# A change to a kernel

A Trainium2 kernel in Tile for eight cores. Each change is traced through the code before it is run; then its result is given, and at the end why.

## The inputs

From the reference program:

~~~python
kernel_name = 'mk_adaln_d1_jaxref_r8_0e0a1a'
~~~

The reference program's inputs, by name, type and shape, before any split over the cores:

~~~text
L0_attn_hidden_states: bfloat16 [32, 256, 128]
L0_attn_w_q: bfloat16 [32, 128]
L0_attn_w_k: bfloat16 [32, 128]
L0_attn_w_v: bfloat16 [32, 128]
L0_attn_w_o: bfloat16 [128, 32]
L0_attn_gate: bfloat16 [1]
L0_attn_memory: bfloat16 [32, 32]
L0_attn_memory_norm: bfloat16 [32]
L0_ffn_w_gate: bfloat16 [8, 128]
L0_ffn_W1: bfloat16 [8, 128, 512]
L0_ffn_b1: bfloat16 [8, 512]
L0_ffn_W2: bfloat16 [8, 512, 128]
L0_ffn_b2: bfloat16 [8, 128]
L0_c: bfloat16 [32, 128]
L0_wmod: bfloat16 [128, 768]
~~~

## The kernel

This version passes the check below. Lines that stand in the diff are not repeated here, as marked.

~~~python
# ... lines 1 to 4 stand in the diff
from concourse.replica_groups import get_dma_mask_from_physical, logical_to_physical_core_id
F32 = mybir.dt.float32
BF = mybir.dt.bfloat16
ALU = mybir.AluOpType
ACTF = mybir.ActivationFunctionType
AX = mybir.AxisListType
POOL = mybir.EngineType.Pool
SP = mybir.EngineType.SP
P = 128
LN_EPS = 1e-5
EPS = 1e-6
E = 8
def input_shard_spec():
    ax = ("core_a", "core_b", "hbm")
    return {"L0_attn_hidden_states": (ax, None, None), "L0_c": (ax, None)}
def route_to_root(arm):
    rank = arm.logical % 8
    base = arm.logical - rank
    phys = [logical_to_physical_core_id(base + r, arm.node_id_4) for r in range(8)]
    masks = [get_dma_mask_from_physical(p, phys[0]) for p in phys]
    root = PhysicalAddress.from_phys(phys[0], node_id=arm.node_id_4)
    return rank, root, masks[rank], sum(bin(m).count("1") for m in masks)
def kernel(tc, ins, outs):
    nc = tc.nc
    out = outs[0]
    x_d = ins["L0_attn_hidden_states"]
    with (
        tc.sbuf_pool(name="const", bufs=1) as cp,
        tc.sbuf_pool(name="work", bufs=2) as wp,
        tc.sbuf_pool(name="gel", bufs=8) as gp,
# ... lines 35 to 40 stand in the diff
            if not wide:
                return pf.tile(shape, dtype, name=name, tag="f")
# ... lines 43 to 50 stand in the diff
        wmod = cp.tile([P, 768], BF, name="wmod")
        c_sb = cp.tile([4, P], BF, name="c_sb")
        ident = cp.tile([P, P], BF, name="ident")
        mask = cp.tile([P, 2, 64], BF, name="mask")
        mem32 = cp.tile([32, 33], BF, name="mem32")
        wo4 = cp.tile([P, 4, 32], BF, name="wo4")
        gate_bc = cp.tile([P, 1], BF, name="gate_bc")
        wg_sb = cp.tile([E, P], BF, name="wg_sb")
        b1_sb = cp.tile([E, 512], BF, name="b1_sb")
        b2_sb = cp.tile([E, P], BF, name="b2_sb")
        w1 = cp.tile([P, E, 512], BF, name="w1")
        w2 = cp.tile([P, E, 4, P], BF, name="w2")
        for b in range(2):
            nc.sync.dma_start(out=x_sb[0][:, b], in_=xv[:, b])
# ... lines 65 to 70 stand in the diff
        nc.sync.dma_start(out=x_sb[1][:], in_=xv[:, 2:4])
        nc.sync.dma_start(out=wo4[:], in_=ins["L0_attn_w_o"][:, :].unsqueeze(1).to_broadcast([P, 4, 32]))
        nc.sync.dma_start(out=wg_sb[:], in_=ins["L0_ffn_w_gate"][:, :])
        nc.sync.dma_start(out=b1_sb[:], in_=ins["L0_ffn_b1"][:, :])
        nc.sync.dma_start(out=b2_sb[:], in_=ins["L0_ffn_b2"][:, :])
        for lo, hi in ((0, 1), (1, 2), (2, 4), (4, 8)):
            nc.sync.dma_start(out=w1[:, lo:hi], in_=ins["L0_ffn_W1"][lo:hi].rearrange("e d h -> d e h"))
            nc.sync.dma_start(out=w2[:, lo:hi], in_=ins["L0_ffn_W2"][lo:hi].rearrange("e (p c) d -> p e c d", c=4))
        nc.vector.memset(ident[:], 1.0)
        nc.gpsimd.affine_select(out=ident[:], in_=ident[:], compare_op=ALU.is_equal, fill=0.0, base=0,
# ... lines 81 to 87 stand in the diff
        bmask = cp.tile([P, 4, P], BF, name="bmask")
        nc.vector.memset(bmask[:], 0.0)
        for g in range(4):
            nc.vector.memset(bmask[32 * g:32 * g + 32, g, :], 1.0)
        ones32 = cp.tile([32, 32], BF, name="ones32")
        nc.vector.memset(ones32[:], 1.0)
        am = [cp.tile([P, 2, 4, 2, 64], BF, name=f"am{ph}") for ph in range(2)]
        v1 = [cp.tile([P, 2, 2, 33], BF, name=f"v1{ph}") for ph in range(2)]
        for ph in range(2):
            nc.vector.memset(v1[ph][:, :, :, 32:33], 1.0)
        wog = cp.tile([P, 4, 2, P], BF, name="wog")
        nc.vector.memset(wog[:], 0.0)
        def stats(mv, src, lo, hi):
            st = wp.tile([P, 4, 6], F32, name="st")
            for g in range(lo, hi):
                nc.vector.bn_stats(out=st[:, g], in_=src(g))
            for g in range(lo, hi):
                nc.vector.bn_aggr(out=mv[:, g], in_=st[:, g])
        def rsqrt(rs, mv, lo, hi):
            ve = wp.tile([P, 4], F32, name="ve")
            nc.vector.tensor_scalar_add(ve[:, lo:hi], mv[:, lo:hi, 1], LN_EPS)
            nc.gpsimd.tensor_tensor(out=rs[:, lo:hi], in0=ve[:, lo:hi], in1=mhalf[:, lo:hi], op=ALU.pow)
        def moments(name):
            return cp.tile([P, 4, 2], F32, name="mv" + name), cp.tile([P, 4], F32, name="rs" + name)
        def x_tile(ph):
            return lambda g: x_sb[ph][:, g // 2, (g % 2) * P:(g % 2 + 1) * P]
        def normalize(eng, dst, src, mv, rs, g):
            eng.tensor_scalar(out=dst[:, g], in0=src(g), scalar1=mv[:, g, 0:1], scalar2=rs[:, g:g + 1],
                              op0=ALU.subtract, op1=ALU.mult)
        def transposes(n, bb, name, wide):
            t_ps = ps([P, 2, P], BF, name, wide)
            for j in range(2):
                nc.tensor.transpose(t_ps[:, j], n[:, 2 * bb + j], ident[:])
            return t_ps
        def modulate(h, t_ps, ph, i, bb, act):
            b = 2 * ph + bb
            dst, src = h[:, bb], t_ps[:]
            if i == 0:
                dst = dst.rearrange("d a q -> d (a q)").rearrange("d (h j q) -> d j h q", h=2, j=2)
                src = src.rearrange("d j (h q) -> d j h q", h=2)
            if act:
                nc.scalar.activation(out=dst, in_=src, func=ACTF.Identity, scale=modT[:, i + 1, b:b + 1], bias=modT[:, i, b:b + 1])
            else:
                nc.vector.tensor_scalar(out=dst, in0=src, scalar1=modT[:, i + 1, b:b + 1], scalar2=modT[:, i, b:b + 1],
                                        op0=ALU.mult, op1=ALU.add)
        def scores(pr, wide):
            qs, qB, ks = pr
            a = []
            for hk, hq in ((0, 0), (0, 1), (1, 1)):
                t = ps([P, 4, 64], F32, "a", wide)
# ... lines 138 to 152 stand in the diff
            for g in range(4):
                for hh in range(2):
                    nc.tensor.matmul(mn[:, 1, g], lhsT=am[ph][:, hh, g], rhs=v1[ph][:, hh, g // 2], start=hh == 0, stop=hh == 1)
            return mn
        def combine(mn):
            dn = wp.tile([P, 2, 4], F32, name="dn")
            nc.vector.tensor_scalar_max(dn[:], mn[:, :, :, 32], EPS)
            rd = wp.tile([P, 2, 4], F32, name="rd")
            nc.vector.reciprocal(rd[:], dn[:])
            cmb = wp.tile([P, 4, 2, 32], BF, name="cmb")
            nc.vector.tensor_tensor(out=cmb[:].rearrange("p g t e -> p t g e"), in0=mn[:, :, :, 0:32],
                                    in1=rd[:].unsqueeze(3).to_broadcast([P, 2, 4, 32]), op=ALU.mult)
            return cmb
        def residual_start(ph, wide):
            x2 = []
            for bb in range(2):
                x2_ps = ps([P, 2, P], F32, "x2", wide)
# ... lines 170 to 187 stand in the diff
            for g in range(4):
# ... lines 189 to 223 stand in the diff
            kp = ps([P, 2, P], F32, "kp")
            for bb in range(2):
                for g in (2 * bb, 2 * bb + 1):
                    nc.tensor.matmul(qp[32 * g:32 * g + 32], lhsT=wT[:, 0:32], rhs=h[:, g // 2, :, g % 2],
                                     start=True, stop=True, tile_position=(0, 32 * g))
                nc.tensor.matmul(kp[64 * bb:64 * bb + 64], lhsT=wT[:, 32:96], rhs=h[:, bb],
                                 start=True, stop=True, tile_position=(0, 64 * bb))
            vp = ps([P, 2, 2, 32], F32, "vp")
            for bb in range(2):
                for hh in range(2):
                    nc.tensor.matmul(vp[:, hh, bb], lhsT=h[:, bb, hh].rearrange("d j q -> d (j q)"), rhs=wT[:, 96:128],
                                     start=True, stop=True)
            yield
            qe = wp.tile([P, P], F32, name="qe")
            nc.vector.tensor_scalar_min(qe[:], qp[:], 0.0)
            ke = wp.tile([P, 2, P], F32, name="ke")
            nc.scalar.activation(out=ke[:], in_=kp[:], func=ACTF.Relu, scale=-1.0)
            nc.scalar.activation(out=qe[:], in_=qe[:], func=ACTF.Exp)
            nc.scalar.activation(out=ke[:], in_=ke[:], func=ACTF.Exp, scale=-1.0)
            yield
            qs = cp.tile([P, P], BF, name=f"qs{ph}")
            nc.vector.scalar_tensor_tensor(out=qs[:], in0=qp[:], scalar=0.0, in1=qe[:], op0=ALU.max, op1=ALU.add)
            qB = cp.tile([P, 4, P], BF, name=f"qB{ph}")
            qeng = nc.gpsimd if ph else nc.vector
            qeng.tensor_tensor(out=qB[:], in0=qs[:].unsqueeze(1).to_broadcast([P, 4, P]), in1=bmask[:], op=ALU.mult)
            ks = cp.tile([P, 2, P], BF, name=f"ks{ph}")
            for hh in range(2):
                nc.vector.scalar_tensor_tensor(out=ks[:, hh], in0=kp[:, hh], scalar=0.0, in1=ke[:, hh], op0=ALU.max, op1=ALU.add)
            yield
            nc.vector.tensor_scalar_mul(v1[ph][:, :, :, 0:32], vp[:], gl[:])
            yield qs, qB, ks
        x2f = lambda x2: (lambda g: x2[g // 2][:, g % 2])
        cT_ps = ps([P, 4], F32, "cT_ps")
        nc.tensor.matmul(cT_ps[:], lhsT=c_sb[:], rhs=ident[0:4, 0:4], start=True, stop=True)
        ns_ps = ps([32, 1], F32, "ns_ps")
        nc.tensor.matmul(ns_ps[:], lhsT=ones32[:], rhs=mem32[:, 32:33], start=True, stop=True)
        mvA, rsA = moments("A")
        stats(mvA, x_tile(0), 0, 2)
        rsqrt(rsA, mvA, 0, 2)
        hc = cp.tile([P, 4], F32, name="hc")
# ... lines 264 to 271 stand in the diff
        nc.vector.scalar_tensor_tensor(out=silT[:], in0=th_c[:], scalar=1.0, in1=hc[:], op0=ALU.add, op1=ALU.mult)
        modT_ps = ps([P, 5, 4], F32, "modT_ps")
        for i, j in enumerate((0, 1, 3, 4, 2)):
            nc.tensor.matmul(modT_ps[:, i], lhsT=wmod[:, j * P:(j + 1) * P], rhs=silT[:], start=True, stop=True)
        n1A = wp.tile([P, 4, P], BF, name="n1")
        for g in range(2):
            normalize(nc.vector, n1A, x_tile(0), mvA, rsA, g)
        tA0 = transposes(n1A, 0, "hT_ps", True)
        wT_ps = ps([P, 96], BF, "wT_ps")
        nc.tensor.transpose(wT_ps[:], wst[:], ident[0:96, 0:96])
        modT = cp.tile([P, 4, 4], F32, name="modT")
        nc.vector.tensor_copy(out=modT[:, 0::2], in_=modT_ps[:, 0:4:2])
# ... lines 284 to 433 stand in the diff
                              pid=root.pnc, routing_id=root.rid, dma_engine_mask=mask_)
                if rank == 0:
# ... lines 436 to 470 stand in the diff
            for k in range(n):
                gelu(k)
                if k >= 1:
# ... lines 474 to 480 stand in the diff
~~~

## The check

Each version is built for the chip and then run in the instruction-level simulator with its race detector on. The run must end, and the outputs must be finite and agree with the reference within bounds. A version can fail by a data race, a semaphore race, a deadlock, NaN or inf, wrong values, a read of memory that it has not written, or a refusal by the build. The simulator fills memory that was never written with NaN and refuses most reads of bytes that still belong to an earlier tile. Tile gives a tile its slot at its first write; tiles of one tag take their slots in the order in which the code first writes them, while other ready work may be reordered; a deadlock over slots is found when the kernel is built. The race detector takes semaphore waits and drains, with what follows from them, as order. Queue order serves between TensorE's matmuls and transposes, except in the row-tile case below; on another engine it does not order a compute instruction's write after an earlier compute instruction's read, whatever the distance. It also counts as data races, when nothing orders them, two engines on one PSUM bank and 32-partition quadrant, reads included; two matmuls from different row tiles of one tiling mode into one bank and quadrant; and two Pool instructions in which different Q7 cores both read or both write the same 16 partitions, the cores being counted from each operand's start partition. A wait on an engine's compute instruction covers its earlier compute instructions. Most reads of SBUF or PSUM bytes last written under another tensor's name are refused, padding included.

## Change 1, to the kernel above

~~~diff
--- before.py
+++ after.py
@@ -1,4 +1,3 @@
-from contextlib import ExitStack
 from concourse import bass, mybir
 from concourse.libnrt import PhysicalAddress
 from concourse.masks import make_identity
@@ -35,6 +34,7 @@
         tc.psum_pool(name="pl1", bufs=3) as pl1,
         tc.psum_pool(name="py", bufs=2) as py,
         tc.psum_pool(name="pf", bufs=3) as pf,
+        tc.manual_schedule(),
     ):
         turn = [0]
         def ps(shape, dtype, name, wide=True):
@@ -43,8 +43,6 @@
             pool, tag = [(pf, "f"), (pl1, "hp"), (py, "yp"), (pf, "f"), (pl1, "hp"), (py, "yp"), (pf, "f"), (pl1, "hp")][turn[0] % 8]
             turn[0] += 1
             return pool.tile(shape, dtype, name=name, tag=tag)
-        front = ExitStack()
-        front.enter_context(tc.manual_schedule())
         xv = x_d[:, :, :].rearrange("b (p j) d -> p b (j d)", j=2)
         x_sb = [cp.tile([P, 2, 256], BF, name=f"x_sb{ph}") for ph in range(2)]
         wst = cp.tile([96, P], BF, name="wst")
@@ -65,6 +63,7 @@
         nc.scalar.dma_start(out=c_sb[:], in_=ins["L0_c"][:, :])
         nc.scalar.dma_start(out=wmod[:], in_=ins["L0_wmod"][:, :])
         nc.scalar.preload_act_table(ACTF.Exp)
+        nc.scalar.dma_start(out=gate_bc[:], in_=ins["L0_attn_gate"][:].unsqueeze(0).to_broadcast([P, 1]))
         nc.sync.dma_start(out=wst[0:32], in_=ins["L0_attn_w_q"][:, :])
         nc.sync.dma_start(out=wst[32:64], in_=ins["L0_attn_w_k"][:, :])
         nc.sync.dma_start(out=wst[64:96], in_=ins["L0_attn_w_v"][:, :])
@@ -81,7 +80,6 @@
                                 pattern=[[-1, P]], channel_multiplier=1)
         nc.gpsimd.dma_start(out=mem32[:, 32:33], in_=ins["L0_attn_memory_norm"][:].unsqueeze(1))
         nc.gpsimd.dma_start(out=mem32[:, 0:32], in_=ins["L0_attn_memory"][:, :])
-        nc.gpsimd.dma_start(out=gate_bc[:], in_=ins["L0_attn_gate"][:].unsqueeze(0).to_broadcast([P, 1]))
         nc.vector.memset(mask[:], 1.0)
         mhalf = cp.tile([P, 4], F32, name="mhalf")
         nc.vector.memset(mhalf[:], -0.5)
@@ -138,15 +136,15 @@
                 nc.tensor.matmul(t[:], lhsT=ks[:, hk], rhs=qB[:, :, 64 * hq:64 * hq + 64], start=True, stop=True)
                 a.append(t)
             return a
-        def masked(ph, a, act):
+        def masked(ph, a, eng):
             mb = mask[:].unsqueeze(1).to_broadcast([P, 2, 2, 64])
             for k, (hk, hq) in enumerate(((0, 0), (1, 1))):
                 nc.vector.tensor_tensor(out=am[ph][:, hk, :, hq].rearrange("p (b j) q -> p b j q", b=2),
                                         in0=a[2 * k][:].rearrange("p (b j) q -> p b j q", b=2), in1=mb, op=ALU.mult)
-            if act:
+            if eng is nc.scalar:
                 nc.scalar.copy(out=am[ph][:, 0, :, 1], in_=a[1][:])
             else:
-                nc.vector.tensor_copy(out=am[ph][:, 0, :, 1], in_=a[1][:])
+                eng.tensor_copy(out=am[ph][:, 0, :, 1], in_=a[1][:])
         def readout(ph, pr, wide):
             mn = ps([P, 2, 4, 33], F32, "mn", wide)
             nc.tensor.matmul(mn[:, 0], lhsT=pr[0][:], rhs=memB[:], start=True, stop=True)
@@ -170,18 +168,24 @@
                 nc.tensor.matmul(x2_ps[:], lhsT=ident[:], rhs=x_sb[ph][:, bb], start=True, stop=False)
                 x2.append(x2_ps)
             return x2
-        def residual(ph, cmb, x2, wide):
-            ct = wp.tile([P, 2, P], BF, name="ct")
+        def residual_T(cmb, wide):
             ct_ps = ps([P, 2, P], BF, "ct_ps", wide)
             for bb in range(2):
                 nc.tensor.transpose(ct_ps[:, bb], cmb[:, 2 * bb:2 * bb + 2].rearrange("p j t e -> p (j t e)"), ident[:])
+            return ct_ps
+        def residual_copy(ct_ps):
+            ct = wp.tile([P, 2, P], BF, name="ct")
             nc.vector.tensor_copy(out=ct[:], in_=ct_ps[:])
+            return ct
+        def residual(ph, ct, x2):
             for bb in range(2):
                 nc.tensor.matmul(x2[bb][:], lhsT=ct[:, bb], rhs=wog[:, 2 * ph + bb], start=False, stop=True)
-        def router(h2, wide):
+        def logits(h2, wide):
             lg_ps = ps([P, 4, E], F32, "lg_ps", wide)
             for g in range(4):
-                nc.tensor.matmul(lg_ps[:, g], lhsT=h2[:, g // 2, g % 2], rhs=wgT[:], start=True, stop=True)
+                nc.tensor.matmul(lg_ps[:, g], lhsT=h2[:, g // 2, g % 2], rhs=st["wgT"][:], start=True, stop=True)
+            return lg_ps
+        def router(lg_ps):
             lg = wp.tile([P, 4, E], F32, name="lg")
             nc.vector.tensor_copy(out=lg[:], in_=lg_ps[:])
             t8 = wp.tile([P, 4, 8], F32, name="t8")
@@ -189,35 +193,45 @@
                 nc.vector.max(out=t8[:, g], in_=lg[:, g])
             dl = wp.tile([P, 4, E], F32, name="dl")
             nc.vector.tensor_tensor(out=dl[:], in0=lg[:], in1=t8[:, :, 0:1].to_broadcast([P, 4, E]), op=ALU.subtract)
-            er = wp.tile([P, 4, E], F32, name="er")
+            cw = wp.tile([P, 4, E], F32, name="cw")
+            nc.vector.tensor_tensor(out=cw[:], in0=lg[:], in1=t8[:, :, 1:2].to_broadcast([P, 4, E]), op=ALU.is_ge)
+            yield
             th = wp.tile([P, 4, E], F32, name="th")
             nc.scalar.activation(out=th[:], in_=dl[:], func=ACTF.Tanh, scale=0.5)
+            yield
             nc.vector.tensor_scalar(out=th[:], in0=th[:], scalar1=-0.5, scalar2=0.5, op0=ALU.mult, op1=ALU.add)
+            er = wp.tile([P, 4, E], F32, name="er")
             nc.vector.reciprocal(er[:], th[:])
             nc.vector.tensor_scalar_add(er[:], er[:], -1.0)
-            cw = wp.tile([P, 4, E], F32, name="cw")
-            nc.vector.tensor_tensor(out=cw[:], in0=lg[:], in1=t8[:, :, 1:2].to_broadcast([P, 4, E]), op=ALU.is_ge)
+            yield
             se = wp.tile([P, 4], F32, name="se")
             nc.vector.reduce_sum(out=se[:], in_=er[:], axis=AX.X)
+            nc.vector.tensor_tensor(out=cw[:], in0=cw[:], in1=er[:], op=ALU.mult)
             ri = wp.tile([P, 4], F32, name="ri")
             nc.vector.reciprocal(ri[:], se[:])
-            nc.vector.tensor_tensor(out=cw[:], in0=cw[:], in1=er[:], op=ALU.mult)
             nc.vector.tensor_tensor(out=cw[:], in0=cw[:], in1=ri[:].unsqueeze(2).to_broadcast([P, 4, E]), op=ALU.mult)
-            return cw
-        def bias_start(cw):
             cwb = wp.tile([P, 4, E], BF, name="cwb")
-            nc.vector.tensor_copy(out=cwb[:], in_=cw[:])
+            nc.gpsimd.tensor_copy(out=cwb[:], in_=cw[:])
+            yield cw, cwb
+        def bias_T(cwb):
             cwT_ps = ps([E, 4, P], BF, "cwT_ps", False)
             for g in range(4):
                 nc.tensor.transpose(cwT_ps[:, g], cwb[:, g], ident[:])
+            return cwT_ps
+        def bias_copy(cwT_ps):
             cwT = wp.tile([E, 4, P], BF, name="cwT")
             nc.vector.tensor_copy(out=cwT[:], in_=cwT_ps[:])
+            return cwT
+        def bias_mm(cwT):
             bb_ps = ps([P, 4, P], F32, "bb_ps", False)
             for g in range(4):
                 nc.tensor.matmul(bb_ps[:, g], lhsT=cwT[:, g], rhs=b2_sb[:], start=True, stop=True)
-            acc = wp.tile([P, 4, P], F32, name="acc")
-            nc.vector.tensor_copy(out=acc[:], in_=bb_ps[:])
-            return acc
+            return bb_ps
+        def bias_fold(bb_ps, ph, x2s):
+            t = wp.tile([P, 2, 2, P], F32, name="gbb")
+            gv = gb[:, 2 * ph:2 * ph + 2].unsqueeze(2).to_broadcast([P, 2, 2, P])
+            nc.vector.tensor_tensor(out=t[:], in0=bb_ps[:].rearrange("p (b j) d -> p b j d", b=2), in1=gv, op=ALU.mult)
+            nc.gpsimd.tensor_tensor(out=x2s[:], in0=x2s[:], in1=t[:], op=ALU.add)
         def project(ph, hs):
             h = hs[:].rearrange("d b a q -> d b (a q)").rearrange("d b (h j q) -> d b h j q", h=2, j=2)
             qp = ps([P, P], F32, "qp")
@@ -264,8 +278,6 @@
         nc.vector.tensor_scalar_mul(hc[:], cT_ps[:], 0.5)
         th_c = cp.tile([P, 4], F32, name="th_c")
         nc.scalar.activation(out=th_c[:], in_=hc[:], func=ACTF.Tanh)
-        tg = cp.tile([P, 1], F32, name="tg")
-        nc.scalar.activation(out=tg[:], in_=gate_bc[:], func=ACTF.Tanh, scale=0.5)
         stats(mvA, x_tile(0), 2, 4)
         rsqrt(rsA, mvA, 2, 4)
         silT = cp.tile([P, 4], BF, name="silT")
@@ -284,150 +296,212 @@
         nc.vector.tensor_scalar_add(modT[:, 1::2], modT_ps[:, 1:4:2], 1.0)
         hA = wp.tile([P, 2, 2, P], BF, name="hT")
         modulate(hA, tA0, 0, 0, 0, True)
+        wT = cp.tile([P, P], BF, name="wT")
+        nc.vector.tensor_copy(out=wT[:, 0:64], in_=wT_ps[:, 0:64])
         for g in range(2, 4):
             normalize(nc.vector, n1A, x_tile(0), mvA, rsA, g)
         tA1 = transposes(n1A, 1, "hT_ps", True)
-        sg = cp.tile([P, 1], F32, name="sg")
-        nc.vector.tensor_scalar(out=sg[:], in0=tg[:], scalar1=0.5, scalar2=0.5, op0=ALU.mult, op1=ALU.add)
-        wT = cp.tile([P, P], BF, name="wT")
-        nc.vector.tensor_copy(out=wT[:, 0:64], in_=wT_ps[:, 0:64])
         nc.vector.tensor_copy(out=wT[:, 64:128], in_=wT_ps[:, 32:96])
         modulate(hA, tA1, 0, 0, 1, False)
+        tg = cp.tile([P, 1], F32, name="tg")
+        nc.scalar.activation(out=tg[:], in_=gate_bc[:], func=ACTF.Tanh, scale=0.5)
         gaa = cp.tile([P, 4], F32, name="gaa")
         nc.scalar.activation(out=gaa[:], in_=modT_ps[:, 4], func=ACTF.Abs, scale=2.0)
+        gas = cp.tile([P, 4], F32, name="gas")
+        nc.vector.tensor_scalar(out=gas[:], in0=modT_ps[:, 4], scalar1=0.0, scalar2=-0.5, op0=ALU.is_ge, op1=ALU.add)
+        rep32 = cp.tile([32, 4, 32], BF, name="rep32")
+        nc.gpsimd.tensor_copy(out=rep32[:], in_=ident[0:32, 0:32].unsqueeze(1).to_broadcast([32, 4, 32]))
+        gl = cp.tile([P, 1], F32, name="gl")
+        nc.gpsimd.tensor_scalar(out=gl[:], in0=tg[:], scalar1=-0.5, scalar2=0.5, op0=ALU.mult, op1=ALU.add)
+        sg = cp.tile([P, 1], F32, name="sg")
+        nc.gpsimd.tensor_scalar(out=sg[:], in0=tg[:], scalar1=0.5, scalar2=0.5, op0=ALU.mult, op1=ALU.add)
+        gaT = cp.tile([P, 4], F32, name="gaT")
+        nc.vector.scalar_tensor_tensor(out=gaT[:], in0=gaa[:], scalar=0.5, in1=gas[:], op0=ALU.max, op1=ALU.mult)
+        gm = cp.tile([32, 1], F32, name="gm")
+        nc.vector.scalar_tensor_tensor(out=gm[:], in0=ns_ps[:], scalar=EPS, in1=sg[0:32], op0=ALU.is_ge, op1=ALU.mult)
+        nc.gpsimd.tensor_scalar_mul(mem32[:, 0:32], mem32[:, 0:32], gm[:])
         nc.gpsimd.affine_select(out=mask[:], in_=mask[:], compare_op=ALU.is_ge, fill=0.0, base=63,
                                 pattern=[[1, 2], [1, 64]], channel_multiplier=-1)
         nc.gpsimd.affine_select(out=mask[0:64], in_=mask[0:64], compare_op=ALU.is_ge, fill=0.0, base=0,
                                 pattern=[[0, 2], [1, 64]], channel_multiplier=-1)
-        for ph in range(2):
-            nc.gpsimd.memset(am[ph][:, 1, :, 0], 0.0)
         pA = project(0, hA)
         next(pA)
-        gl = cp.tile([P, 1], F32, name="gl")
-        nc.vector.tensor_scalar(out=gl[:], in0=tg[:], scalar1=-0.5, scalar2=0.5, op0=ALU.mult, op1=ALU.add)
-        gm = cp.tile([32, 1], F32, name="gm")
-        nc.vector.scalar_tensor_tensor(out=gm[:], in0=ns_ps[:], scalar=EPS, in1=sg[0:32], op0=ALU.is_ge, op1=ALU.mult)
-        gas = cp.tile([P, 4], F32, name="gas")
-        nc.vector.tensor_scalar(out=gas[:], in0=modT_ps[:, 4], scalar1=0.0, scalar2=-0.5, op0=ALU.is_ge, op1=ALU.add)
-        nc.vector.tensor_scalar_mul(mem32[:, 0:32], mem32[:, 0:32], gm[:])
-        gaT = cp.tile([P, 4], F32, name="gaT")
-        nc.vector.scalar_tensor_tensor(out=gaT[:], in0=gaa[:], scalar=0.5, in1=gas[:], op0=ALU.max, op1=ALU.mult)
-        rep32 = cp.tile([32, 4, 32], BF, name="rep32")
-        nc.vector.tensor_copy(out=rep32[:], in_=ident[0:32, 0:32].unsqueeze(1).to_broadcast([32, 4, 32]))
         woG = cp.tile([P, 4, P], BF, name="woG")
-        def scale_wo(b):
-            nc.scalar.activation(out=woG[:, b], in_=wo4[:].rearrange("p r e -> p (r e)"), func=ACTF.Identity, scale=gaT[:, b:b + 1])
+        mvB, rsB = moments("B")
+        stB = wp.tile([P, 4, 6], F32, name="st")
+        nc.vector.bn_stats(out=stB[:, 0], in_=x_tile(1)(0))
         next(pA)
-        mvB, rsB = moments("B")
-        stats(mvB, x_tile(1), 0, 4)
-        rsqrt(rsB, mvB, 0, 4)
+        for g in range(1, 4):
+            nc.vector.bn_stats(out=stB[:, g], in_=x_tile(1)(g))
+        mem_ps = ps([P, 33], F32, "mem_ps")
+        nc.tensor.matmul(mem_ps[:], lhsT=rep32[:].rearrange("p r k -> p (r k)"), rhs=mem32[:], start=True, stop=True)
+        memB = cp.tile([P, 4, 33], BF, name="memB")
+        nc.vector.tensor_tensor(out=memB[:], in0=mem_ps[:].unsqueeze(1).to_broadcast([P, 4, 33]),
+                                in1=bmask[:, :, 0:33], op=ALU.mult)
+        nc.gpsimd.memset(am[0][:, 1, :, 0], 0.0)
         next(pA)
         projA = next(pA)
         for b in range(4):
-            scale_wo(b)
-        mem_ps = ps([P, 33], F32, "mem_ps")
-        nc.tensor.matmul(mem_ps[:], lhsT=rep32[:].rearrange("p r k -> p (r k)"), rhs=mem32[:], start=True, stop=True)
+            nc.scalar.activation(out=woG[:, b], in_=wo4[:].rearrange("p r e -> p (r e)"), func=ACTF.Identity, scale=gaT[:, b:b + 1])
         aA = scores(projA, True)
-        memB = cp.tile([P, 4, 33], BF, name="memB")
-        nc.vector.tensor_tensor(out=memB[:], in0=mem_ps[:].unsqueeze(1).to_broadcast([P, 4, 33]),
-                                in1=bmask[:, :, 0:33], op=ALU.mult)
-        masked(0, aA, True)
+        masked(0, aA, nc.scalar)
         wog_ps = ps([P, 4, P], BF, "wog_ps")
+        mnA = readout(0, projA, True)
         for b in range(4):
             nc.tensor.transpose(wog_ps[:, b], woG[:, b], ident[:])
-        mnA = readout(0, projA, True)
         x2A = residual_start(0, True)
         nc.scalar.copy(out=wog[64:128, :, 1], in_=wog_ps[64:128])
         nc.scalar.copy(out=wog[0:64, :, 0], in_=wog_ps[0:64])
+        for g in range(4):
+            nc.vector.bn_aggr(out=mvB[:, g], in_=stB[:, g])
+        rsqrt(rsB, mvB, 0, 4)
         n1B = wp.tile([P, 4, P], BF, name="n1")
-        for g in range(2):
+        cmbA = combine(mnA)
+        nc.gpsimd.memset(am[1][:, 1, :, 0], 0.0)
+        hB = wp.tile([P, 2, 2, P], BF, name="hT")
+        ct_ps = residual_T(cmbA, True)
+        normalize(nc.vector, n1B, x_tile(1), mvB, rsB, 0)
+        ctA = residual_copy(ct_ps)
+        residual(0, ctA, x2A)
+        normalize(nc.vector, n1B, x_tile(1), mvB, rsB, 1)
+        tB = transposes(n1B, 0, "hT_ps", True)
+        modulate(hB, tB, 1, 0, 0, True)
+        mv2A, rs2A = moments("2A")
+        stats(mv2A, x2f(x2A), 0, 2)
+        rsqrt(rs2A, mv2A, 0, 2)
+        for g in range(2, 4):
             normalize(nc.vector, n1B, x_tile(1), mvB, rsB, g)
-        cmbA = combine(mnA)
-        normalize(nc.vector, n1B, x_tile(1), mvB, rsB, 2)
-        residual(0, cmbA, x2A, True)
-        normalize(nc.vector, n1B, x_tile(1), mvB, rsB, 3)
-        hB = wp.tile([P, 2, 2, P], BF, name="hT")
-        for bb in range(2):
-            modulate(hB, transposes(n1B, bb, "hT_ps", True), 1, 0, bb, True)
-        mv2A, rs2A = moments("2A")
-        for lo in (0, 2):
-            stats(mv2A, x2f(x2A), lo, lo + 2)
-            rsqrt(rs2A, mv2A, lo, lo + 2)
+        tB = transposes(n1B, 1, "hT_ps", True)
+        modulate(hB, tB, 1, 0, 1, True)
+        stats(mv2A, x2f(x2A), 2, 4)
+        rsqrt(rs2A, mv2A, 2, 4)
         pB = project(1, hB)
         next(pB)
-        next(pB)
-        g4_ps = ps([4, P], F32, "g4_ps")
-        nc.tensor.matmul(g4_ps[:], lhsT=silT[:], rhs=wmod[:, 5 * P:6 * P], start=True, stop=True)
-        b1_ps = ps([P, 4, E], BF, "b1_ps")
-        for c in range(4):
-            nc.tensor.transpose(b1_ps[:, c], b1_sb[:, c::4], ident[0:E, 0:E])
-        nc.scalar.preload_act_table(ACTF.Gelu)
         n2A = wp.tile([P, 4, P], BF, name="n2")
         h2A = wp.tile([P, 2, 2, P], BF, name="h2T")
         for g in range(2):
             normalize(nc.vector, n2A, x2f(x2A), mv2A, rs2A, g)
-        modulate(h2A, transposes(n2A, 0, "h2T_ps", True), 0, 2, 0, True)
+        next(pB)
+        nc.scalar.preload_act_table(ACTF.Gelu)
+        t2 = transposes(n2A, 0, "h2T_ps", True)
         for g in range(2, 4):
             normalize(nc.vector, n2A, x2f(x2A), mv2A, rs2A, g)
+        b1_ps = ps([P, 4, E], BF, "b1_ps")
+        for c in range(4):
+            nc.tensor.transpose(b1_ps[:, c], b1_sb[:, c::4], ident[0:E, 0:E])
+        modulate(h2A, t2, 0, 2, 0, False)
+        t2 = transposes(n2A, 1, "h2T_ps", True)
         b1T = cp.tile([P, 4, E], F32, name="b1T")
         nc.vector.tensor_copy(out=b1T[:], in_=b1_ps[:])
-        modulate(h2A, transposes(n2A, 1, "h2T_ps", True), 0, 2, 1, False)
-        wgT_ps = ps([P, E], BF, "wgT_ps")
-        nc.tensor.transpose(wgT_ps[:], wg_sb[:], ident[0:E, 0:E])
-        wgT = cp.tile([P, E], BF, name="wgT")
-        nc.vector.tensor_copy(out=wgT[:], in_=wgT_ps[:])
-        next(pB)
-        projB = next(pB)
-        front.close()
+        modulate(h2A, t2, 0, 2, 1, False)
         every = cp.tile([P, 4, 8, 256], BF, name="every")
-        cwA = router(h2A, False)
-        x2sA = wp.tile([P, 2, 2, P], F32, name="x2s")
-        for bb in range(2):
-            nc.vector.tensor_copy(out=x2sA[:, bb], in_=x2A[bb][:])
-        accA = bias_start(cwA)
-        aB = scores(projB, False)
-        masked(1, aB, False)
-        mnB = readout(1, projB, False)
-        cmbB = combine(mnB)
-        x2B = residual_start(1, False)
-        residual(1, cmbB, x2B, False)
-        mv2B, rs2B = moments("2B")
-        for lo in (0, 2):
-            stats(mv2B, x2f(x2B), lo, lo + 2)
-            rsqrt(rs2B, mv2B, lo, lo + 2)
-        x2sB = wp.tile([P, 2, 2, P], F32, name="x2s")
-        for bb in range(2):
-            nc.vector.tensor_copy(out=x2sB[:, bb], in_=x2B[bb][:])
-        n2B = wp.tile([P, 4, P], BF, name="n2")
-        for g in range(4):
-            normalize(nc.vector, n2B, x2f(x2B), mv2B, rs2B, g)
-        h2B = wp.tile([P, 2, 2, P], BF, name="h2T")
-        for bb in range(2):
-            modulate(h2B, transposes(n2B, bb, "h2T_ps", False), 1, 2, bb, False)
-        cwB = router(h2B, False)
-        accB = bias_start(cwB)
-        sel = cp.tile([4, 4, P], BF, name="sel")
-        nc.vector.tensor_copy(out=sel[:], in_=ident[0:4, 0:4].unsqueeze(2).to_broadcast([4, 4, P]))
-        g4 = cp.tile([4, P], BF, name="g4")
-        g4a = cp.tile([4, P], F32, name="g4a")
-        nc.scalar.activation(out=g4a[:], in_=g4_ps[:], func=ACTF.Abs, scale=2.0)
-        g4s = cp.tile([4, P], F32, name="g4s")
-        nc.vector.tensor_scalar(out=g4s[:], in0=g4_ps[:], scalar1=0.0, scalar2=-0.5, op0=ALU.is_ge, op1=ALU.add)
-        nc.vector.scalar_tensor_tensor(out=g4[:], in0=g4a[:], scalar=0.5, in1=g4s[:], op0=ALU.max, op1=ALU.mult)
-        gb_ps = ps([P, 4, P], F32, "gb_ps", False)
-        for b in range(4):
-            nc.tensor.matmul(gb_ps[:, b], lhsT=sel[:, b, :], rhs=g4[:], start=True, stop=True)
+        x2s = [wp.tile([P, 2, 2, P], F32, name="x2s") for ph in range(2)]
+        acc = [wp.tile([P, 4, P], F32, name="acc") for ph in range(2)]
         gb = cp.tile([P, 4, P], F32, name="gb")
-        nc.vector.tensor_copy(out=gb[:], in_=gb_ps[:])
-        st = {0: (h2A, x2sA, cwA, accA), 1: (h2B, x2sB, cwB, accB)}
+        st = {"h2": {0: h2A}, "cw": {}}
+        def beside():
+            v = {}
+            def w_gate():
+                v["wgT_ps"] = ps([P, E], BF, "wgT_ps", False)
+                nc.tensor.transpose(v["wgT_ps"][:], wg_sb[:], ident[0:E, 0:E])
+                st["wgT"] = cp.tile([P, E], BF, name="wgT")
+                nc.vector.tensor_copy(out=st["wgT"][:], in_=v["wgT_ps"][:])
+                next(pB)
+                st["pB"] = next(pB)
+            def start_router(ph):
+                v["r"] = router(v["lg"])
+                next(v["r"])
+            def end_router(ph):
+                st["cw"][ph], v["cwb"] = next(v["r"])
+            def x2_copy(ph, x2):
+                for bb in range(2):
+                    nc.vector.tensor_copy(out=x2s[ph][:, bb], in_=x2[bb][:])
+            def gate_b():
+                g4_ps = ps([4, P], F32, "g4_ps", False)
+                nc.tensor.matmul(g4_ps[:], lhsT=silT[:], rhs=wmod[:, 5 * P:6 * P], start=True, stop=True)
+                g4n = cp.tile([4, P], F32, name="g4n")
+                nc.vector.tensor_scalar(out=g4n[:], in0=g4_ps[:], scalar1=-0.25, scalar2=None, op0=ALU.min)
+                g4s = cp.tile([4, P], F32, name="g4s")
+                nc.vector.tensor_scalar(out=g4s[:], in0=g4_ps[:], scalar1=0.0, scalar2=None, op0=ALU.is_ge)
+                g4p = cp.tile([4, P], F32, name="g4p")
+                nc.vector.scalar_tensor_tensor(out=g4p[:], in0=g4_ps[:], scalar=0.25, in1=g4s[:], op0=ALU.max, op1=ALU.mult)
+                nc.gpsimd.tensor_scalar(out=g4s[:], in0=g4s[:], scalar1=-1.0, scalar2=1.0, op0=ALU.mult, op1=ALU.add)
+                nc.gpsimd.tensor_tensor(out=g4n[:], in0=g4n[:], in1=g4s[:], op=ALU.mult)
+                v["g4"] = cp.tile([4, P], BF, name="g4")
+                nc.gpsimd.tensor_tensor(out=v["g4"][:], in0=g4p[:], in1=g4n[:], op=ALU.add)
+                v["sel"] = cp.tile([4, 4, P], BF, name="sel")
+                nc.gpsimd.tensor_copy(out=v["sel"][:], in_=ident[0:4, 0:4].unsqueeze(2).to_broadcast([4, 4, P]))
+            def gate_b_mm():
+                gb_ps = ps([P, 4, P], F32, "gb_ps", False)
+                for b in range(4):
+                    nc.tensor.matmul(gb_ps[:, b], lhsT=v["sel"][:, b, :], rhs=v["g4"][:], start=True, stop=True)
+                nc.vector.tensor_copy(out=gb[:], in_=gb_ps[:])
+            def put(k, f):
+                v[k] = f()
+            mv2B, rs2B = moments("2B")
+            n2B = wp.tile([P, 4, P], BF, name="n2")
+            h2B = wp.tile([P, 2, 2, P], BF, name="h2T")
+            st["h2"][1] = h2B
+            return [
+                (0, w_gate),
+                (1, lambda: x2_copy(0, x2A)),
+                (1, lambda: put("lg", lambda: logits(h2A, False))),
+                (2, lambda: start_router(0)),
+                (3, lambda: next(v["r"])),
+                (3, lambda: put("a", lambda: scores(st["pB"], False))),
+                (4, lambda: next(v["r"])),
+                (5, lambda: end_router(0)),
+                (6, lambda: masked(1, v["a"], nc.vector)),
+                (8, lambda: put("mn", lambda: readout(1, st["pB"], False))),
+                (9, lambda: put("cT", lambda: bias_T(v["cwb"]))),
+                (10, lambda: put("cmb", lambda: combine(v["mn"]))),
+                (11, lambda: put("cwT", lambda: bias_copy(v["cT"]))),
+                (12, lambda: put("ct_ps", lambda: residual_T(v["cmb"], False))),
+                (13, lambda: put("ct", lambda: residual_copy(v["ct_ps"]))),
+                (14, lambda: put("x2", lambda: residual_start(1, False))),
+                (14, lambda: residual(1, v["ct"], v["x2"])),
+                (15, lambda: stats(mv2B, x2f(v["x2"]), 0, 2)),
+                (15, lambda: rsqrt(rs2B, mv2B, 0, 2)),
+                (16, lambda: stats(mv2B, x2f(v["x2"]), 2, 4)),
+                (16, lambda: rsqrt(rs2B, mv2B, 2, 4)),
+                (18, lambda: [normalize(nc.vector, n2B, x2f(v["x2"]), mv2B, rs2B, g) for g in range(0, 2)]),
+                (19, lambda: [normalize(nc.vector, n2B, x2f(v["x2"]), mv2B, rs2B, g) for g in range(2, 4)]),
+                (19, lambda: x2_copy(1, v["x2"])),
+                (20, lambda: put("t0", lambda: transposes(n2B, 0, "h2T_ps", False))),
+                (21, lambda: modulate(h2B, v["t0"], 1, 2, 0, False)),
+                (21, lambda: put("t1", lambda: transposes(n2B, 1, "h2T_ps", False))),
+                (22, lambda: modulate(h2B, v["t1"], 1, 2, 1, False)),
+                (24, lambda: put("lg", lambda: logits(h2B, False))),
+                (25, lambda: start_router(1)),
+                (27, lambda: next(v["r"])),
+                (28, lambda: next(v["r"])),
+                (29, lambda: end_router(1)),
+                (30, gate_b),
+                (32, gate_b_mm),
+                (33, lambda: put("bb", lambda: bias_mm(v["cwT"]))),
+                (33, lambda: bias_fold(v["bb"], 0, x2s[0])),
+                (34, lambda: put("cT", lambda: bias_T(v["cwb"]))),
+                (36, lambda: put("cwT", lambda: bias_copy(v["cT"]))),
+                (38, lambda: put("bb", lambda: bias_mm(v["cwT"]))),
+                (38, lambda: bias_fold(v["bb"], 1, x2s[1])),
+            ]
         ov = out[:, :, :].rearrange("(r b) (p j) d -> b p r (j d)", b=4, j=2)
-        def ship(cc, ph, bb, x2s, acc):
+        pre = [wp.tile([P, 4, P], F32, name="pre") for ph in range(2)]
+        def prepare(ph):
+            fo = wp.tile([P, 2, 2, P], F32, name="fo")
+            gv = gb[:, 2 * ph:2 * ph + 2].unsqueeze(2).to_broadcast([P, 2, 2, P])
+            nc.vector.tensor_tensor(out=fo[:], in0=acc[ph][:].rearrange("p (b j) d -> p b j d", b=2), in1=gv, op=ALU.mult)
+            nc.vector.tensor_tensor(out=pre[ph][:], in0=fo[:].rearrange("p b j d -> p (b j) d"),
+                                    in1=x2s[ph][:].rearrange("p b j d -> p (b j) d"), op=ALU.add)
+        def ship(cc, ph, bb, yp):
             b = 2 * ph + bb
-            fo = wp.tile([P, 2, P], F32, name="fo")
-            nc.vector.tensor_tensor(out=fo[:], in0=acc[:, 2 * bb:2 * bb + 2],
-                                    in1=gb[:, b].unsqueeze(1).to_broadcast([P, 2, P]), op=ALU.mult)
+            t = wp.tile([P, 2, P], F32, name="t")
+            for j in range(2):
+                g = 2 * bb + j
+                nc.vector.scalar_tensor_tensor(out=t[:, j], in0=yp[:, g], scalar=st["cw"][ph][:, g, E - 1:E], in1=gb[:, b],
+                                               op0=ALU.mult, op1=ALU.mult)
             ob = cp.tile([P, 2, P], BF, name=f"ob{b}")
-            nc.vector.tensor_tensor(out=ob[:], in0=fo[:], in1=x2s[:, bb], op=ALU.add)
+            nc.vector.tensor_tensor(out=ob[:], in0=t[:], in1=pre[ph][:, 2 * bb:2 * bb + 2], op=ALU.add)
             for arm in tc.SwitchCoreId([POOL, SP], n=256):
                 rank, root, mask_, arrivals = route_to_root(arm)
                 cc.remote_dma(every[:, b, rank], ob[:].rearrange("p j d -> p (j d)"), remote_sem=cc.sems[b],
@@ -436,35 +510,41 @@
                     cc.wait_inc(cc.sems[b], arrivals, acquire=[every[:, b]])
                     nc.sync.dma_start(out=ov[b], in_=every[:, b])
         with tc.collective(replica_groups=[list(range(8))], shared_outs=[every[:]], sems=4) as cc:
-            steps = [(ph, e, c) for ph in range(2) for e in range(E) for c in range(4)]
+            steps = [(ph, e, c, (0, 1)) for ph in range(2) for e in range(E) for c in range(4)][:-4]
+            steps += [(1, E - 1, c, (bb,)) for bb in range(2) for c in range(4)]
             hps, gs, yps = {}, {}, {}
+            def tiles(k):
+                bbs = steps[k][3]
+                return slice(2 * bbs[0], 2 * bbs[-1] + 2)
             def layer1(k):
-                ph, e, c = steps[k]
-                h2 = st[ph][0]
+                ph, e, c, bbs = steps[k]
                 hps[k] = pl1.tile([P, 4, P], F32, name="hp", tag="hp")
-                nc.tensor.matmul(hps[k][:], lhsT=w1[:, e, c::4], rhs=h2[:].rearrange("d b j p -> d (b j) p"), start=True, stop=True)
+                nc.tensor.matmul(hps[k][:, tiles(k)], lhsT=w1[:, e, c::4],
+                                 rhs=st["h2"][ph][:].rearrange("d b j p -> d (b j) p")[:, tiles(k)], start=True, stop=True)
             def gelu(k):
-                ph, e, c = steps[k]
+                ph, e, c, bbs = steps[k]
                 gs[k] = gp.tile([P, 4, P], BF, name="g")
-                nc.scalar.activation(out=gs[k][:], in_=hps.pop(k)[:], func=ACTF.Gelu, bias=b1T[:, c, e:e + 1])
+                nc.scalar.activation(out=gs[k][:, tiles(k)], in_=hps.pop(k)[:, tiles(k)], func=ACTF.Gelu, bias=b1T[:, c, e:e + 1])
             def layer2(k):
-                ph, e, c = steps[k]
+                ph, e, c, bbs = steps[k]
                 if c == 0:
-                    yps[ph, e] = py.tile([P, 4, P], F32, name="yp", tag="yp")
-                for g in range(4):
-                    nc.tensor.matmul(yps[ph, e][:, g], lhsT=gs[k][:, g], rhs=w2[:, e, c], start=c == 0 and g == 0, stop=c == 3 and g == 3)
+                    yps[ph, e, bbs] = py.tile([P, 4, P], F32, name="yp", tag="yp")
+                yp = yps[ph, e, bbs]
+                ts = range(2 * bbs[0], 2 * bbs[-1] + 2)
+                for g in ts:
+                    nc.tensor.matmul(yp[:, g], lhsT=gs[k][:, g], rhs=w2[:, e, c], start=c == 0 and g == ts[0],
+                                     stop=c == 3 and g == ts[-1])
                 del gs[k]
-            def accumulate(k):
-                ph, e, c = steps[k]
-                if c < 3:
-                    return
-                h2, x2s, cw, acc = st[ph]
-                yp = yps.pop((ph, e))
-                for g in range(4):
-                    nc.vector.scalar_tensor_tensor(out=acc[:, g], in0=yp[:, g], scalar=cw[:, g, e:e + 1],
-                                                   in1=acc[:, g], op0=ALU.mult, op1=ALU.add)
-                    if e == E - 1 and g % 2:
-                        ship(cc, ph, g // 2, x2s, acc)
+            def accumulate(ph, e, gr):
+                yp = yps[ph, e, (0, 1)]
+                for g in gr:
+                    cw = st["cw"][ph][:, g, e:e + 1]
+                    if e == 0:
+                        nc.vector.tensor_scalar_mul(acc[ph][:, g], yp[:, g], cw)
+                    else:
+                        nc.vector.scalar_tensor_tensor(out=acc[ph][:, g], in0=yp[:, g], scalar=cw, in1=acc[ph][:, g],
+                                                       op0=ALU.mult, op1=ALU.add)
+            side = beside()
             n = len(steps)
             layer1(0)
             layer1(1)
@@ -474,7 +554,17 @@
                     layer2(k - 1)
                 if k + 2 < n:
                     layer1(k + 2)
-                if k >= 1:
-                    accumulate(k - 1)
+                while side and side[0][0] <= k:
+                    side.pop(0)[1]()
+                ph, e, r = (k - 5) // 32, (k - 5) % 32 // 4, (k - 5) % 4
+                if k >= 5 and (ph, e) != (1, E - 1):
+                    if e < E - 1 and r < 2:
+                        accumulate(ph, e, (2 * r, 2 * r + 1))
+                    elif e == E - 2 and r == 2:
+                        prepare(ph)
+                    elif e == E - 1 and r < 2:
+                        ship(cc, ph, r, yps[ph, e, (0, 1)])
+                if k == n - 4:
+                    ship(cc, 1, 0, yps[1, E - 1, (0,)])
             layer2(n - 1)
-            accumulate(n - 1)
+            ship(cc, 1, 1, yps[1, E - 1, (1,)])
~~~

### Trace

1. The hunks in diff order.
 - The `ExitStack` import goes, and `tc.manual_schedule()` now covers the whole kernel, not just the front.
 - The `gate_bc` load moves from the Pool queue to the Activation queue.
 - `masked` takes an engine. `residual`, `router` and the bias code split into stages, and `bias_fold` (tile `gbb`, reads `gb`, updates `x2s`) is new.
 - The front is reordered: `stB`, `gl`, `sg`, `rep32`, the `mem32` scaling on Pool, and the `am` memsets.
 - The second half becomes `beside()`, a list of (step, action) pairs, with `x2s`, `acc` and `gb` allocated before it.
 - `prepare` (tiles `fo`, `pre`) and a new `ship` replace the old one.
 - `steps` grows to 60 + 8 = 68 entries, the last expert of half 1 being split by `bb`. The loop gains the side list and a `(ph, e, r)` schedule taken from `k - 5`.

2. New Pool and Vector operands. `rep32`, `gl`, `sg`, the `mem32` scaling, `cwb`, the tail of `gate_b`, and the `x2s` add of `bias_fold` all read and write SBUF tiles on Pool. The PSUM reads (`modT_ps`, `ns_ps`, `g4_ps`, `bb_ps`) stay on Vector, one PSUM input each. The Trainium skill's PSUM page bars Pool from PSUM, and no line here breaks that. `gm` reads `sg[0:32]`, written above it. `gate_bc` is loaded before `tg` reads it.

3. Wide PSUM slots. The turn order is f, hp, yp, f, hp, yp, f, hp.
 - Tiles 0 to 9 are `cT_ps` f, `ns_ps` hp, `modT_ps` yp, `tA0` f, `wT_ps` hp, `tA1` yp, `qp` f, `kp` hp, `vp` f, `mem_ps` hp.
 - Tiles 10 to 19 are the three `a` tiles yp, f, hp, then `wog_ps` yp, `mnA` f, `x2A` hp and f, `ct_ps` hp, and the two `tB` yp, f.
 - Tiles 20 to 25 are `qp` hp, `kp` yp, `vp` f, `t2` hp, `b1_ps` f, `t2` hp.
 - Up to here each reuse finds a tile whose last reader is already written. For instance, tile 23 takes the slot of `ct_ps`, read by `residual_copy`.

4. Does `layer1(1)` block? At the loop's start `x2A[0]` (tile 15, read again at k=1 by `x2_copy`) and B's `qp` (tile 20, read again in `w_gate` at k=0) hold two hp slots, and `layer1(0)` takes the third. `layer1(1)` then needs `gelu(0)` to finish, which the code writes after it. `gelu(0)` runs on ScalarE and needs only `layer1(0)` and `b1T`, both earlier. With order fixed per engine there is no cycle: `layer1(1)` waits for `gelu(0)`, and `layer1(2)` for `gelu(1)`. Whether manual scheduling also holds a global order is not printed, so no deadlock is established.

5. Narrow f slots.
 - At k=0, `x2A[1]` and B's `vp` hold two; `wgT_ps` takes the one that `b1_ps` left. `vp` ends in the second `next(pB)`, `x2A[1]` at k=1.
 - `lg` (k=1) is read at k=2, so the three score tiles at k=3 find three slots. They are read at k=6, before `mn` at 8.
 - `cT` at 9, `ct_ps` at 12, and the two `x2` tiles at 14, which live until 19. `t0` is read at 21 before `t1` is written.
 - At 30, 32 and 33 one tile each is made and read at once. This closes.

6. yp slots. B's `kp` ends at k=0. `yps[0,0]` is first written at k=1 and `[0,1]` at k=5; `[0,0]` is accumulated at k=5 and 6, before `[0,2]` at k=9. At the end, `[1,6]` starts at k=57 and is accumulated at 61 and 62. The `(0,)` tile starts at k=61 in the slot of `[1,5]`, read at 57 and 58. The `(1,)` tile starts at k=65 in the slot of `[1,6]`. This closes.

7. Names reused in `v`. `v["cwT"]` is made at 11, used at 33, remade at 36 and used at 38. `v["cwb"]` is set at 5, used at 9, reset at 29 and used at 34. `st["cw"][0]` is set at k=5 inside the side loop, which precedes the accumulate block of the same trip, so `accumulate(0, 0, (0, 1))` at k=5 finds it. The expert-0 form `tensor_scalar_mul` is the first write of `acc`, so nothing unwritten is read there.

8. When does `prepare(ph)` run, and is `gb` ready? It runs under `elif e == E - 2 and r == 2`, so e=6, r=2. For ph=0, `k - 5` must be 6·4 + 2 = 26, giving k=31: `26 // 32` = 0, `26 % 32 // 4` = 6, `26 % 4` = 2. `prepare(0)` reads `gv = gb[:, 0:2]` in its first `tensor_tensor`.
 The only write of `gb` is `nc.vector.tensor_copy(out=gb[:], in_=gb_ps[:])` in `gate_b_mm`, listed as `(32, gate_b_mm)`. The side loop is `while side and side[0][0] <= k`, so at k=31 the last entry taken is `(30, gate_b)`, which writes only `g4` and `sel`. The allocation `gb = cp.tile([P, 4, P], F32, name="gb")` writes nothing.
 So `prepare(0)` is issued one trip before the first write of `gb`. Both are Vector instructions in code order, so no wait can put the later write ahead of the read. The tile has not been written, and by Tile's rule does not even have its slot yet.

9. Does the addend arrive in time? `bias_fold(v["bb"], 0, x2s[0])` stands at 33, while `prepare(0)` copies `x2s[0]` into `pre[0]` at 31. The b2 term of half 0 is therefore lost too, which alone would give wrong values. For ph=1, `prepare(1)` falls at k = 5 + 32 + 26 = 63, after the fold at 38 and `gb` at 32, so half 1 is sound.

10. Shipping. `ship(cc, 0, 0)` and `ship(cc, 0, 1)` come at k=33 and 34 and read `pre[0]`. `ship(cc, 1, 0)` at k=64 follows `layer2(63)`, the last of `bb` 0, in the same trip. The last `ship` follows `layer2(67)`. Each uses its own `cc.sems[b]` with one wait of `arrivals`, and its own `ob`. No semaphore fault shows.

11. Weighing. The read of `gb` at k=31 before its only write at k=32 is certain on every schedule, since it is fixed by the order in which the code is traced. The lost b2 term is equally certain but would show only in the final comparison. The hp wait of step 4 is only a possibility. The forecast is failure by a read of memory that was never written, met at `prepare(0)`.

Verdict before the run: it reads memory that it has not written, or goes out of bounds (chance of passing: 4 in 100).

### Result

The version read memory that it had not written, or went out of bounds.

~~~text
concourse.bass_interp.WorkerFailure: Worker process crashed during simulation: 1 (exit code 1), 2 (exit code 1), 3 (exit code 1), 4 (exit code 1), 5 (exit code 1), 6 (exit code 1), 7 (exit code 1), 8 (exit code 1)
Worker 1 raised RuntimeError: Attempt to read data for sbuf tensor gb_422 (id: 83) accessed memory that's uninitialized
(The other workers' errors are in this exception's `raised`, and on stderr.)
~~~

## Trying a fix

Step 8 found this: `gb_422` is `gb`, read by `prepare(0)` at k=31, while `gate_b_mm` stands at 32. Step 9's late fold at 33 is the same slip. Both producers must precede trip 31's `prepare`; moving the side entries keeps the staged design.

~~~diff
--- before.py
+++ after.py
@@ -474,11 +474,11 @@
                 (24, lambda: put("lg", lambda: logits(h2B, False))),
                 (25, lambda: start_router(1)),
+                (26, gate_b),
                 (27, lambda: next(v["r"])),
                 (28, lambda: next(v["r"])),
+                (28, gate_b_mm),
                 (29, lambda: end_router(1)),
-                (30, gate_b),
-                (32, gate_b_mm),
-                (33, lambda: put("bb", lambda: bias_mm(v["cwT"]))),
-                (33, lambda: bias_fold(v["bb"], 0, x2s[0])),
+                (30, lambda: put("bb", lambda: bias_mm(v["cwT"]))),
+                (30, lambda: bias_fold(v["bb"], 0, x2s[0])),
                 (34, lambda: put("cT", lambda: bias_T(v["cwb"]))),
                 (36, lambda: put("cwT", lambda: bias_copy(v["cT"]))),
~~~

`gb` is now written at 28 and `x2s[0]` folded at 30, both before `prepare(0)` at 31. `v["cwT"]` from 11 is still half 0's, since its remake stays at 36. The moved PSUM tiles are each read at once, after `lg` is read at 25, so three f slots suffice. The build accepted the slot order before. What remains is a fault in shipping or in values that the early stop hid. Chance of passing: 88 in 100.

The patched version passed the check.

The run confirms that with `gb` written at 28 and the fold at 30 the check passes; the patched version was not run on a chip. The patch cures both halves of the fault, since the producers now come before `prepare(0)` at 31. The patch writes no wait and gives up no part of the change; only the step numbers and the order of the side entries change, with `gate_b` and `gate_b_mm` now ahead of `end_router(1)`. The printed code shows no other place to mend: half 1 is prepared at 63. The gate move and the fold move were not tested apart.

## Why change 1 failed

The rule is the check's refusal to read unwritten memory. `prepare(0)` and the copy into `gb` both run on Vector, and the copy was traced later, as a write after that read, so no schedule could move it ahead. Before the change `gb` was filled and `acc` seeded with the b2 term in straight code ahead of the loop.

A chip would be harmed too (not run): by the code it would multiply `acc[0]` by whatever the slot held and ship that, with half 0's b2 term missing.

The trace in hindsight. The forecast was right, by the true cause, and step 8 decided it.

Step 8 has one false phrase: `gate_b` "writes only `g4` and `sel`". It also writes `g4_ps`, `g4n`, `g4s` and `g4p`; it does not write `gb`, so the finding stands. Step 2's "stay on Vector" is also inexact: `gaa` reads `modT_ps[:, 4]` on ScalarE. No printed Pool line reads PSUM, so that step's finding holds.

Step 9's second fault recounts too, though the failing run stopped before its values could show. The patched version lacks it, with the fold at 30 ahead of `prepare(0)`.

Step 4's doubt about a slot deadlock, left open on unprinted builder behaviour, is settled: the failing version was built and reached the simulator, and the patched version ran to its end.

To carry over. When work is moved into a list keyed by step number, compute the trip of every consumer driven by a separate formula, and compare it with the trip of the producer's list entry, both for first writes and for in-place additions such as the bias fold.
